# A change to a kernel

A Trainium2 kernel in raw Bass. Each change is traced through the code before it is run; then its result is given, and at the end why.

## The inputs

From the reference program:

~~~python
kernel_name = 'mk_decoder_postln_d2_seqx_r8_d598a5'
~~~

The reference program's inputs, by name, type and shape:

~~~text
x: float32 [32, 128, 128]
ctx_1024: float32 [32, 128, 128]
L0_attn_Wq: float32 [128, 128]
L0_attn_bq: float32 [128]
L0_attn_Wk: float32 [128, 128]
L0_attn_bk: float32 [128]
L0_attn_Wv: float32 [128, 128]
L0_attn_bv: float32 [128]
L0_attn_Wo: float32 [128, 128]
L0_attn_bo: float32 [128]
L0_attn_dist_scale: float32 []
L0_attn_W1: float32 [128, 512]
L0_attn_b1: float32 [512]
L0_attn_W2: float32 [512, 128]
L0_attn_b2: float32 [128]
L0_attn_ln1_g: float32 [128]
L0_attn_ln1_b: float32 [128]
L0_attn_ln2_g: float32 [128]
L0_attn_ln2_b: float32 [128]
L0_xattn_Wq: float32 [128, 128]
L0_xattn_bq: float32 [128]
L0_xattn_Wk: float32 [128, 128]
L0_xattn_bk: float32 [128]
L0_xattn_Wv: float32 [128, 128]
L0_xattn_bv: float32 [128]
L0_xattn_Wo: float32 [128, 128]
L0_xattn_bo: float32 [128]
L0_ffn_Wg: float32 [8, 128]
L0_ffn_W1: float32 [8, 256, 128]
L0_ffn_b1: float32 [8, 256]
L0_ffn_W2: float32 [8, 256, 128]
L0_ffn_b2: float32 [8, 256]
L0_ffn_W3: float32 [8, 128, 256]
L0_ffn_b3: float32 [8, 128]
L1_attn_w_qkv: float32 [128, 384]
L1_attn_w_proj: float32 [128, 128]
L1_attn_b_proj: float32 [128]
L1_xattn_Wi: float32 [128, 128]
L1_xattn_bi: float32 [128]
L1_xattn_Wg: float32 [128, 128]
L1_xattn_bg: float32 [128]
L1_xattn_A: float32 [128, 128]
L1_xattn_Bm: float32 [128, 128]
L1_xattn_Wo: float32 [128, 128]
L1_xattn_bo: float32 [128]
L1_xattn_decay: float32 [1, 16, 1]
L1_ffn_switch_w: float32 [128, 8]
L1_ffn_switch_b: float32 [8]
L1_ffn_w1: float32 [8, 128, 512]
L1_ffn_b1: float32 [8, 512]
L1_ffn_w2: float32 [8, 512, 128]
L1_ffn_b2: float32 [8, 128]
~~~

## The kernel

This version passes the check below. Parts that the changes do not touch are left out, as marked.

~~~python
from contextlib import ExitStack
import numpy as np
import concourse.bass as bass
from concourse import mybir
F32 = mybir.dt.float32
BF16 = mybir.dt.bfloat16
I32 = mybir.dt.int32
U32 = mybir.dt.uint32
ACT = mybir.ActivationFunctionType
ALU = mybir.AluOpType
AX = mybir.AxisListType
P = 128
BATCH = 32
SLOTS = 4
TURNS = BATCH // SLOTS
HEADS = 16
DH = P // HEADS
G = 4
VC = 32
SCALE = float(np.float32(1.0) / np.sqrt(np.float32(DH)))
EPS = 1e-5
MASKED = -1e30
WINDOW = 64
# ... lines 24 to 30 left out
class Chain:
    def __init__(self, eng, sem, turn, per_turn):
        self.eng, self.sem, self.turn, self.per_turn, self.count = eng, sem, turn, per_turn, 0
    def mark(self, ins):
        ins.then_inc(self.sem, 1)
        self.count += 1
        return self.sem, self.turn * self.per_turn + self.count
    def wait(self, step):
        self.eng.wait_ge(*step)
    def close(self):
        assert self.count == self.per_turn, f"per_turn should be {self.count}"
LEAD = 8
def give_leads(eng, ctx):
    for sem in ctx.led:
# ... lines 45 to 50 left out
    def sem(self, name, lead=0):
        self.sems.append(self.nc.alloc_semaphore(name))
        if lead:
            self.led.append(self.sems[-1])
        return self.sems[-1]
# ... lines 56 to 60 left out
def bcast(ap, n):
    return ap.unsqueeze(2).to_broadcast([ap.shape[0], ap.shape[1], n])
# ... lines 63 to 76 left out
def load_constants(nc, ctx, d):
    c = dict()
    loads = []
    def sb(name, shape, dt=F32):
        return ctx.enter_context(nc.sbuf_tensor("c_" + name, shape, dt))
    def packed(name, members):
        tile, at = sb(name, [P, sum(n for _, n in members)]), 0
# ... lines 84 to 94 left out
    c["bias0"] = sb("bias0", [P, HEADS, P])
# ... lines 96 to 135 left out
            nc.vector.scalar_tensor_tensor(out=c["bias0"][:], in0=repeat(c["dist"][:], HEADS), scalar=c["nds"][:],
                                           in1=c["bias0"][:], op0=ALU.mult, op1=ALU.add).then_inc(made, 1)
            dve.wait_ge(made, 1)
    return c
def norm_buffers(nc, ctx, tag, c):
    def sb(name, shape):
        return ctx.enter_context(nc.sbuf_tensor(f"{tag}_{name}", shape, F32))
# ... lines 143 to 145 left out
def dve_norm_begin(nc, dve, n, chain, src, src_step, gain=None):
# ... lines 147 to 161 left out
def dve_norm_end(nc, dve, n, chain, index, src, steps, dst, offset=None, free=None, done=None):
    steps = list(steps)
    dve.wait_ge(n["rstd_ready"], index + 1)
    for s in range(SLOTS):
        if free:
            free(s)
        if offset:
            chain.wait(steps[s])
            ins = nc.vector.scalar_tensor_tensor(out=dst[s], in0=src[s], scalar=n["rstd"][:, s:s + 1], in1=offset[s],
                                                 op0=ALU.mult, op1=ALU.add)
        else:
            ins = nc.vector.tensor_scalar(dst[s], src[s], n["mv"][:, s, 0:1], n["rstd"][:, s:s + 1],
                                          ALU.subtract, ALU.mult)
# ... lines 175 to 180 left out
def dve_norm(nc, dve, n, chain, index, src, src_step, dst, affine=None, free=None, done=None):
# ... lines 182 to 186 left out
    nc.gpsimd.tensor_tensor(n["rstd"][:], n["ve"][:], c["minus_half"][:], ALU.pow).then_inc(n["rstd_ready"], 1)
def banks(nc, ctx, tag):
    def by_slot(name):
        return [ctx.enter_context(nc.psum_tensor(f"{tag}_bank_{name}{s}", [P, 512], F32)) for s in range(SLOTS)]
    return dict(x=by_slot("x"), y=by_slot("y"))
LOGITS, COUNTS = 2, 3
def route_buffers(nc, ctx, tag, picks):
    def sb(name, shape, dt=F32):
        return ctx.enter_context(nc.sbuf_tensor(f"{tag}_{name}", shape, dt))
    def sem(name, lead=0):
        return ctx.sem(f"{tag}_{name}", lead)
    return dict(picks=picks, logits=sb("logits", [P, SLOTS, EXPERTS]), top=sb("top", [P, SLOTS, 8]),
                at=sb("at", [P, SLOTS, 8], U32), at_f=sb("at_f", [P, SLOTS, 8]),
# ... lines 200 to 216 left out
        for before in range(s):
# ... lines 218 to 222 left out
def dve_route(nc, dve, r, c, chain, turn, bank, gate_bias, kept):
# ... lines 224 to 231 left out
    else:
        step = chain.mark(nc.vector.tensor_tensor(r["logits"][:], logits, repeat(gate_bias[:], SLOTS), ALU.add))
# ... lines 234 to 244 left out
    for q in range(picks):
        step = chain.mark(nc.vector.tensor_tensor(r["hot"][q][:], repeat(c["iota8"][:], SLOTS),
# ... lines 247 to 265 left out
    step = chain.mark(nc.vector.tensor_tensor(r["place"][:], counts[:, 0:SLOTS, :], repeat(taken[:], SLOTS), ALU.add))
    chain.wait(step)
    after = chain.mark(nc.vector.tensor_tensor(taken[:], counts[:, SLOTS, :], taken[:], ALU.add))
# ... lines 269 to 281 left out
def pool_scatter(nc, pool, r, c, turn, src, dst):
    pool.wait_ge(r["rows_ready"], LEAD + turn + 1)
    stand_alone(pool, c)
    for s in range(SLOTS):
        for q in range(r["picks"]):
            nc.gpsimd.indirect_dma_start(out=dst, out_offset=bass.IndirectOffsetOnAxis(ap=r["row_u"][:, s, q:q + 1], axis=0),
                                         in_=src[s][:], in_offset=None).then_inc(r["scattered"][s], 16)
# ... lines 289 to 292 left out
def ring(nc, ctx, name, shape, n, dt=F32):
    return [ctx.enter_context(nc.sbuf_tensor(f"{name}_{k}", shape, dt)) for k in range(n)]
SHIFT = 4
FRAME = 2 * G
def at(tick, offset, count=BATCH):
    n, rest = divmod(tick - offset, FRAME)
    return n if rest == 0 and 0 <= n < count else None
# ... lines 300 to 302 left out
def unit_at(tick):
    frame, place = divmod(tick, FRAME)
    n = frame - SHIFT * (place // G)
    return (place // G, n, place % G) if 0 <= n < BATCH else None
ENCODE_TICKS = range(-10, FRAME * (BATCH + SHIFT) + 48)
UNIT_NUMBER = {tick: k for k, tick in enumerate(t for t in ENCODE_TICKS if unit_at(t))}
def turns(uses):
    return {use: k for k, use in enumerate(uses)}
VEC_TURNS = turns([("bias", 0)] + [use for tick in ENCODE_TICKS for use in (
# ... lines 312 to 318 stand in the diff
        def sem(name, lead=0):
            return ctx.sem("e_" + name, lead)
        def tiles(name, shape, n=2):
            return ring(nc, ctx, "e_" + name, shape, n)
        def bank(name):
            return ctx.enter_context(nc.psum_tensor(f"e_bank_{name}", [P, 512], F32))
        quad = ctx.enter_context(nc.psum_tensor("e_bank_scores", [P, G, 512], F32))
        turned_bank, mix_bank, vec_bank, act_bank = bank("turned"), bank("mix"), bank("vec"), bank("act")
        r = route_buffers(nc, ctx, "e", 2)
        kept = keep["route0"]
        xin, cin, xc = tiles("x_in", [P, P], 4), tiles("ctx_in", [P, P], 4), tiles("xT_ctxT", [P, 2 * P], 6)
        x_bo, x_ln2b, x1_b2, x2_bo = (tiles("x_bo", [P, P], 4), tiles("x_ln2b", [P, P], 5), tiles("x1_b2", [P, P], 3),
                                      tiles("x2_bo", [P, P], 4))
        qkk, q1 = tiles("q_k_k", [P, 3, P], 6), tiles("q1", [P, P])
        k_place = [tiles("k0_by_place", [P, G, P]), tiles("k1_by_place", [P, G, P])]
        va = [tiles("values0", [P, HEADS, VC], 3), tiles("values1", [P, HEADS, VC], 3)]
        nmax, sc, pr, pt = (tiles("neg_max", [P, G], 4), tiles("scores", [P, G, P], 4), tiles("probs", [P, G, P], 3),
                            tiles("probs_t", [P, G * P]))
        ot, rs, mix, mixT = tiles("mix_t", [P, G * P]), tiles("rsum", [P, HEADS]), tiles("mix", [P, P]), tiles("mixT", [P, P])
        sub1, sub2, sub3, sub4 = tiles("sub1", [P, P]), tiles("sub2", [P, P]), tiles("sub3", [P, P]), tiles("sub4", [P, P])
        x1, x1T, hid = tiles("x1", [P, P]), tiles("x1T", [P, P]), tiles("hidden", [P, FF1])
        x2, x3, xT23 = tiles("x2", [P, P]), tiles("x3", [P, P], 10), tiles("x2T_x3T", [P, 2, P], 7)
        stats, mv = tiles("stats", [P, 6], 8), tiles("mean_var", [P, 2], 8)
        ve, rstd = tiles("var_eps", [P, 1], 8), tiles("rstd", [P, 1], 8)
        bvT, bo = ctx.enter_context(nc.sbuf_tensor("e_bvT", [P, 2, P], F32)), ctx.enter_context(nc.sbuf_tensor("e_bo", [P, 2, P], F32))
        bias3 = ctx.enter_context(nc.sbuf_tensor("e_bias3", [P, 3], F32))
        x_loaded = [sem(f"x_loaded{k}") for k in range(4)]
        ctx_saved, x3_saved = [sem(f"ctx_saved{k}") for k in range(6)], [sem(f"x3_saved{k}") for k in range(10)]
        vec_written, vec_read, act_written, act_read = sem("vec_written"), sem("vec_read"), sem("act_written"), sem("act_read")
        x_summed, x1_b2_ready, x2_bo_ready, k0_ready, k1_ready = (
            sem("x_summed"), sem("x1_b2_ready"), sem("x2_bo_ready"), sem("k0_ready"), sem("k1_ready"))
# ... lines 350 to 356 stand in the diff
        @block.sync
        def _(sp):
            give_leads(sp, ctx)
            def load(n):
                if n >= 4:
                    sp.wait_ge(act_written, ACT_TURNS["x", n - 4] + 1)
                    sp.wait_ge(x_summed, n - 3)
                sp.dma_start(xin[n % 4][:], dram_tile(d["x"], n)).then_inc(x_loaded[n % 4], 16)
                sp.dma_start(cin[n % 4][:], dram_tile(d["ctx"], n)).then_inc(x_loaded[n % 4], 16)
            for n in range(4):
                load(n)
            sp.wait_ge(act_written, ACT_TURNS["x", 0] + 1)
            load_experts(sp, keep, experts0, d, ("m_wgv", "m_wd", "m_bgv", "m_bd"))
            for tick in ENCODE_TICKS:
                if (n := at(tick, -8)) is not None:
                    sp.wait_ge(act_read, ACT_TURNS["x", n] + 1)
                    sp.dma_start(dram_tile(scr["ctxT"], n), xc[n % 6][:, P:2 * P]).then_inc(ctx_saved[n % 6], 16)
                    if n + 4 < BATCH:
                        load(n + 4)
                if (n := at(tick, 51)) is not None:
                    sp.wait_ge(x3_ready, n + 1)
# ... lines 378 to 383 left out
        def _(pool):
            def power(kind, n):
                slot = 2 * kind + n % 2
                pool.wait_ge(var_ready[kind], n + 1)
                nc.gpsimd.tensor_tensor(rstd[slot][:], ve[slot][:], c["minus_half"][:, 0:1], ALU.pow).then_inc(rstd_ready[kind], 1)
            def by_place(att, n):
                nc.gpsimd.tensor_tensor(k_place[att][n % 2][:], repeat(qkk[n % 6][:, 1 + att, :], G), bcast(c["mask_q"][:], P), ALU.mult)\
                    .then_inc((k0_ready, k1_ready)[att], 1)
            for tick in ENCODE_TICKS:
                if (n := at(tick, -8)) is not None:
                    pool.wait_ge(x_loaded[n % 4], (n // 4) * 32 + 32)
                    if n == 0:
                        pool.wait_ge(vec_read, 1)
                    if n >= 4:
                        pool.wait_ge(vec_read, VEC_TURNS["wo0", n - 4] + 1)
                    nc.gpsimd.tensor_tensor(x_bo[n % 4][:], xin[n % 4][:], bo[:, 0, :], ALU.add)
                    if n >= 5:
                        pool.wait_ge(var_ready[2], n - 4)
                    nc.gpsimd.tensor_tensor(x_ln2b[n % 5][:], xin[n % 4][:], c["ln2_b"][:], ALU.add).then_inc(x_summed, 1)
                if (n := at(tick, -6)) is not None:
                    pool.wait_ge(vec_read, VEC_TURNS["qk", n] + 1)
                    if n >= 2:
                        pool.wait_ge(scores_done, UNIT_NUMBER[8 * n - 16] // G + 1)
                    by_place(0, n)
                if (n := at(tick, 26)) is not None:
                    pool.wait_ge(x2_ready, n + 1)
# ... lines 410 to 418 stand in the diff
                    nc.gpsimd.tensor_tensor(x1_b2[n % 3][:], x1[n % 2][:], c["a_b2"][:], ALU.add).then_inc(x1_b2_ready, 1)
                if (n := at(tick, 28)) is not None:
# ... lines 421 to 431 stand in the diff
                if (n := group_at(tick, 80)) is not None:
                    pool_scattered(pool, r, n // SLOTS)
        @block.tensor
        def _(pe):
            def turn(k):
                pe.wait_ge(probs_ready, k + 1)
                if k:
                    pe.wait_ge(probs_t_ready, k)
# ... lines 440 to 442 left out
            def weigh(att, n, g, k):
                pe.wait_ge(probs_t_ready, k + 1)
                if g == 0:
                    pe.wait_ge(act_read, ACT_TURNS["q1v1" if att else "v0", n] + 1)
                    if k:
                        pe.wait_ge(mix_copied, k // G)
                for j in range(G):
                    last = nc.tensor.matmul(mix_bank[32 * j:32 * j + VC, g * P:(g + 1) * P], lhsT=va[att][n % 3][:, G * g + j, :],
                                            rhs=pt[k % 2][:, j * P:(j + 1) * P], start=True, stop=True)
                last.then_inc(mixed, 1)
            def window(k, g):
                if k >= G:
                    pe.wait_ge(bank_read, k - G + g + 1)
                nc.tensor.matmul(quad[:, g, :], lhsT=c["ident_bf"][:], rhs=repeat(c["window_bf"][:], G), start=True, stop=False)
            def scores(att, n, k):
                if att:
                    pe.wait_ge(k1_ready, n + 1)
                    pe.wait_ge(act_read, ACT_TURNS["q1v1", n] + 1)
                else:
                    pe.wait_ge(k0_ready, n + 1)
                    if k:
                        pe.wait_ge(bank_read, k)
                for g in range(G):
                    rows = slice(32 * g, 32 * g + 32)
                    q = q1[n % 2][rows, :] if att else qkk[n % 6][rows, 0, :]
                    last = nc.tensor.matmul(quad[:, g, :], lhsT=q, rhs=k_place[att][n % 2][rows, :, :].rearrange("p j u -> p (j u)"),
                                            start=not att, stop=True)
                last.then_inc(scores_done, 1)
            def vec_free(name, n):
                pe.wait_ge(vec_read, VEC_TURNS[name, n])
            def act_free(name, n):
                pe.wait_ge(act_read, ACT_TURNS[name, n])
            nc.tensor.transpose(act_bank[:, 0:P], c["a_bv"][:], c["ident"][:])
            nc.tensor.transpose(act_bank[:, P:2 * P], c["x_bv"][:], c["ident"][:]).then_inc(act_written, 1)
            pe.wait_ge(act_read, 1)
            nc.tensor.matmul(vec_bank[:, 0:P], lhsT=bvT[:, 0, :], rhs=c["a_wo"][:], start=True, stop=True)
            nc.tensor.matmul(vec_bank[:, P:2 * P], lhsT=bvT[:, 1, :], rhs=c["x_wo"][:], start=True, stop=True).then_inc(vec_written, 1)
            pe.wait_ge(buffers_set, 2)
            for tick in ENCODE_TICKS:
                place = tick % FRAME
                if place % G == 1 and unit_at(tick - 2):
                    weigh(*unit_at(tick - 2), UNIT_NUMBER[tick - 2])
                if unit_at(tick - 1):
# ... lines 486 to 496 stand in the diff
                    pe.wait_ge(act_read, ACT_TURNS["x", n] + 1)
                    vec_free("qk", n)
                    nc.tensor.matmul(vec_bank[:, 0:P], lhsT=c["a_wq"][:], rhs=xc[n % 6][:, 0:P], start=True, stop=True)
# ... lines 500 to 527 stand in the diff
                        pe.wait_ge(x2_ready, n + 1)
                        last = nc.tensor.transpose(act_bank[:, 0:P], x2[n % 2][:], c["ident"][:])
                    if n >= 3:
                        pe.wait_ge(x3_ready, n - 2)
                        last = nc.tensor.transpose(act_bank[:, P:2 * P], x3[(n - 3) % 10][:], c["ident"][:])
                    last.then_inc(act_written, 1)
                if (n := at(tick, 43)) is not None:
                    pe.wait_ge(mix_copied, UNIT_NUMBER[8 * n + 36] // G + 1)
                    vec_free("back1", n)
                    for k in range(G):
                        last = nc.tensor.transpose(vec_bank[:, k * P:(k + 1) * P], ot[1][:, k * P:(k + 1) * P], c["ident"][:])
                    last.then_inc(vec_written, 1)
                if (n := at(tick, 20)) is not None:
                    pe.wait_ge(act_read, ACT_TURNS["hidden", n] + 1)
                    vec_free("w2", n)
                    for k in range(FF1 // P):
                        last = nc.tensor.matmul(vec_bank[:, 0:P], lhsT=hid[n % 2][:, k * P:(k + 1) * P], rhs=c["a_w2"][:, k, :],
                                                start=k == 0, stop=k == FF1 // P - 1)
                    last.then_inc(vec_written, 1)
                if (n := at(tick, 28)) is not None:
                    pe.wait_ge(act_read, ACT_TURNS["x2x3", n] + 1)
                    nc.tensor.matmul(act_bank[:, 0:P], lhsT=c["x_wq"][:], rhs=xT23[n % 7][:, 0, :], start=True, stop=True)
                    nc.tensor.matmul(act_bank[:, P:2 * P], lhsT=xc[n % 6][:, P:2 * P], rhs=c["x_wv"][:], start=True, stop=True)\
                        .then_inc(act_written, 1)
                if (n := group_at(tick, 61)) is not None:
                    pe.wait_ge(act_read, ACT_TURNS["x2x3", n + 3] + 1)
# ... lines 554 to 557 left out
                    last.then_inc(vec_written, 1)
# ... lines 559 to 578 left out
                if (n := at(tick, 46)) is not None:
                    pe.wait_ge(act_read, ACT_TURNS["mix1", n] + 1)
                    vec_free("wo1", n)
                    nc.tensor.matmul(vec_bank[:, 0:P], lhsT=mixT[1][:], rhs=c["x_wo"][:], start=True, stop=True)\
                        .then_inc(vec_written, 1)
                if (n := at(tick, 15)) is not None:
                    pe.wait_ge(x1_ready, n + 1)
                    act_free("x1", n)
                    nc.tensor.transpose(act_bank[:, 0:P], x1[n % 2][:], c["ident"][:]).then_inc(act_written, 1)
                if (n := at(tick, 7)) is not None:
                    pe.wait_ge(mix_copied, UNIT_NUMBER[8 * n] // G + 1)
# ... lines 590 to 592 left out
                    last.then_inc(vec_written, 1)
        @block.scalar
        def _(act):
            def read(name, n):
                act.wait_ge(act_written, ACT_TURNS[name, n] + 1)
            read("bias", 0)
            nc.scalar.activation(bvT[:].rearrange("p a t -> p (a t)"), act_bank[:, 0:2 * P], ACT.Copy).then_inc(act_read, 1)
            act.wait_ge(buffers_set, 2)
            for tick in ENCODE_TICKS:
                for att, offset in ((0, 6), (1, 42)):
                    if (n := at(tick, offset)) is not None:
                        act.wait_ge(mixed, UNIT_NUMBER[tick - 6] + G)
                        nc.scalar.activation(ot[att][:], mix_bank[:], ACT.Copy).then_inc(mix_copied, 1)
                if unit_at(tick):
                    k = UNIT_NUMBER[tick]
                    if unit_at(tick)[0]:
                        act.wait_ge(bank_read, k + 1)
                        nc.scalar.activation(pr[k % 3][:], sc[k % 4][:], ACT.Exp).then_inc(probs_ready, 1)
                    else:
                        act.wait_ge(max_ready, k + 1)
                        for j in range(G):
# ... lines 614 to 627 stand in the diff
                                                    bias=c["a_b1"][:, k:k + 1])
                    last.then_inc(act_read, 1)
                if (n := at(tick, 28, BATCH + 3)) is not None:
                    read("x2x3", n)
                    both = slice(0 if n < BATCH else 1, 2 if n >= 3 else 1)
                    nc.scalar.activation(xT23[n % 7][:, both, :], act_bank[:, 0:2 * P].rearrange("p (a t) -> p a t", t=P)[:, both, :],
                                         ACT.Copy).then_inc(act_read, 1)
                if (n := at(tick, 29)) is not None:
                    read("q1v1", n)
                    nc.scalar.activation(q1[n % 2][:], act_bank[:, 0:P], ACT.Identity, bias=c["x_bq"][:])
                    nc.scalar.activation(va[1][n % 3][:, :, 0:DH], act_bank[:, P:2 * P].rearrange("p (h d) -> p h d", d=DH), ACT.Copy)\
                        .then_inc(act_read, 1)
                if (n := at(tick, 46)) is not None:
                    read("mix1", n)
                    nc.scalar.activation(mixT[1][:], act_bank[:, 0:P], ACT.Copy).then_inc(act_read, 1)
                if (n := at(tick, -9)) is not None:
                    read("x", n)
                    if n >= 6:
                        act.wait_ge(ctx_saved[n % 6], n // 6 * 16)
                    nc.scalar.activation(xc[n % 6][:], act_bank[:, 0:2 * P], ACT.Copy).then_inc(act_read, 1)
                if (n := at(tick, 16)) is not None:
                    read("x1", n)
                    nc.scalar.activation(x1T[n % 2][:], act_bank[:, 0:P], ACT.Copy).then_inc(act_read, 1)
                if unit_at(tick - 1):
                    k = UNIT_NUMBER[tick - 1]
# ... lines 653 to 657 left out
        def _(dve):
# ... lines 659 to 662 left out
            nc.vector.tensor_copy(kept["taken"][:], c["row_base"][:])
            for k, name in enumerate(("a_bq", "a_bk", "x_bk")):
                nc.vector.tensor_copy(bias3[:, k:k + 1], c[name][:])
            dve.wait_ge(buffers_set, 1)
            for k in range(3):
                nc.vector.memset(va[0][k][:, :, DH:DH + 1], 1.0)
                last = nc.vector.memset(va[1][k][:, :, DH:DH + 1], 1.0)
            last.then_inc(buffers_set, 1)
            dve.wait_ge(buffers_set, 2)
# ... lines 672 to 695 stand in the diff
            def of_turn(big, i, q):
                return big[:, i * SLOTS:(i + 1) * SLOTS, q:q + 1].rearrange("p n o -> p (n o)")
            def picked(n):
                i, wide = n // SLOTS, [P, SLOTS, EXPERTS]
                read("logits", n)
                if i:
                    dve.wait_ge(r["ex_ready"], i)
                nc.vector.tensor_copy(r["logits"][:], vec_bank[:, 0:SLOTS * EXPERTS].rearrange("p (s e) -> p s e", e=EXPERTS))\
                    .then_inc(vec_read, 1)
                dve.wait_ge(vec_read, VEC_TURNS["logits", n] + 1)
                stand_alone(dve, c)
                steps = [chain.mark(nc.vector.max(r["top"][:, s, :], r["logits"][:, s, :])) for s in range(SLOTS)]
                for s in range(SLOTS):
                    chain.wait(steps[s])
                    stand_alone(dve, c)
                    step = chain.mark(nc.vector.max_index(r["at"][:, s, :], r["top"][:, s, :], r["logits"][:, s, :]))
                nc.vector.tensor_tensor(r["gap"][:], r["top"][:], r["top"][:, :, 0:1].to_broadcast(wide), ALU.subtract)\
                    .then_inc(r["gap_ready"], 1)
                chain.wait(step)
                chain.wait(chain.mark(nc.vector.tensor_copy(r["at_f"][:], r["at"][:])))
                for q in range(2):
                    step = chain.mark(nc.vector.tensor_tensor(r["hot"][q][:], repeat(c["iota8"][:], SLOTS),
                                                              r["at_f"][:, :, q:q + 1].to_broadcast(wide), ALU.is_equal))
                chain.wait(step)
                nc.vector.tensor_tensor(r["any"][:], r["hot"][0][:], r["hot"][1][:], ALU.add).then_inc(r["hot_ready"], 1)
            def placed(n):
                i, taken = n // SLOTS, kept["taken"]
                dve.wait_ge(r["ex_ready"], i + 1)
                den = chain.mark(nc.vector.tensor_scalar_add(r["den"][:], r["ex"][:, :, 1], 1.0))
                read("counts", n)
                counts = vec_bank[:, 0:(SLOTS + 1) * EXPERTS].rearrange("p (s e) -> p s e", e=EXPERTS)
                place = chain.mark(nc.vector.tensor_tensor(r["place"][:], counts[:, 0:SLOTS, :], repeat(taken[:], SLOTS), ALU.add))
                chain.wait(den)
                den = chain.mark(nc.vector.reciprocal(r["den"][:], r["den"][:]))
                chain.wait(place)
                nc.vector.tensor_tensor(taken[:], counts[:, SLOTS, :], taken[:], ALU.add).then_inc(vec_read, 1)
                steps = [chain.mark(nc.vector.tensor_tensor(r["put"][q][:], r["hot"][q][:], r["place"][:], ALU.mult)) for q in range(2)]
                chain.wait(den)
                stand_alone(dve, c)
                nc.vector.tensor_copy(of_turn(kept["weights"], i, 0), r["den"][:])
                nc.vector.tensor_tensor(of_turn(kept["weights"], i, 1), r["den"][:], r["ex"][:, :, 1], ALU.mult)
                for q in range(2):
                    chain.wait(steps[q])
                    step = chain.mark(nc.vector.reduce_sum(of_turn(kept["rows"], i, q), r["put"][q][:], AX.X))
                chain.wait(step)
# ... lines 741 to 747 stand in the diff
            for tick in ENCODE_TICKS:
                if unit_at(tick):
                    (att, n, g), k = unit_at(tick), UNIT_NUMBER[tick]
                    bank = quad[:, g, :].rearrange("p (j u) -> p j u", j=G)
                    dve.wait_ge(scores_done, k // G + 1)
                    if k >= 4:
# ... lines 754 to 800 stand in the diff
                if (n := group_at(tick, 62)) is not None:
# ... lines 802 to 817 stand in the diff
            return ctx.enter_context(nc.sbuf_tensor(f"{tag}_{name}", shape, dt))
        def sem(name, lead=0):
            return ctx.sem(f"{tag}_{name}", lead)
        tiles, picks = kept["tiles"], kept["picks"]
        need_f, need_i, need = sb("need_f", [P, EXPERTS]), sb("need_i", [P, EXPERTS], I32), sb("need", [P, EXPERTS])
        pad_f, pad = sb("pad_f", [P, EXPERTS]), sb("pad", [P, EXPERTS], U32)
        end, last = sb("end", [P, EXPERTS]), sb("last", [P, 1])
        tile, past = sb("tile", [P, tiles]), sb("past", [P, tiles, EXPERTS])
        weighed, expert, first = sb("weighed", [P, tiles, EXPERTS]), sb("expert", [P, tiles]), sb("first", [P, tiles])
# ... lines 827 to 880 left out
def expert_buffers(nc, ctx, tag, down):
    def sb(name, shape):
        return ctx.enter_context(nc.sbuf_tensor(name + tag, shape, F32))
# ... lines 884 to 891 left out
def phase_experts(nc, c, keep, kept, e, tag, gated, sorted_rows, out_rows, loaded):
    with Phase(nc) as ctx:
        def sb(name, shape, dt=F32):
            return [ctx.enter_context(nc.sbuf_tensor(f"{tag}_{name}{s}", shape, dt)) for s in range(SLOTS)]
        def sem(name, lead=0):
            return ctx.sem(f"{tag}_{name}", lead)
        wide = [ctx.enter_context(nc.psum_tensor(f"{tag}_wide{s}", [P, FF1], F32)) for s in range(SLOTS)]
        turned_rows, sums = ([ctx.enter_context(nc.psum_tensor(f"{tag}_{name}{s}", [P, 512], F32)) for s in range(2)]
                             for name in ("turned_rows", "sums"))
        hidden = FF0 if gated else FF1
# ... lines 902 to 1057 left out
def gather_buffers(nc, ctx, tag, picks, sets=1):
    def sb(name, shape, dt=F32):
        return [ctx.enter_context(nc.sbuf_tensor(f"{tag}_{name}{h}", shape, dt)) for h in range(sets)]
# ... lines 1061 to 1065 left out
def pool_gather(nc, pool, g, c, kept, turn, src, h=0):
# ... lines 1067 to 1079 left out
def phase_decode(nc, c, d, keep, scr, xT_all, experts1):
    with Phase(nc) as ctx:
        def sem(name):
            return ctx.sem("d_" + name)
        def tiles(name, shape, n=2):
            return ring(nc, ctx, "d_" + name, shape, n)
        def bank(name):
            return ctx.enter_context(nc.psum_tensor(f"d_bank_{name}", [P, 512], F32))
        route = keep["route0"]
        quad = ctx.enter_context(nc.psum_tensor("d_bank_scores", [P, G, 512], F32))
        turned_bank, mix_bank, vec_bank, act_bank = bank("turned"), bank("mix"), bank("vec"), bank("act")
        y = [tiles("first", [P, P], 4), tiles("second", [P, P], 4)]
        x3, sub4, x4, x4T, x4_bo = (tiles("x3", [P, P], 4), tiles("sub4", [P, P]), tiles("x4", [P, P]), tiles("x4T", [P, P]),
                                    tiles("x4_bo", [P, P], 7))
        halves, qk, k_place, va = (tiles("halves", [P, G, P]), tiles("q_k_rotated", [P, 2, P]), tiles("k_by_place", [P, G, P]),
                                   tiles("values", [P, HEADS, VC], 4))
        nmax, sc, pr, pt = (tiles("neg_max", [P, G], 4), tiles("scores", [P, G, P], 4), tiles("probs", [P, G, P], 3),
                            tiles("probs_t", [P, G * P]))
        ot, rs, mix, mixT = tiles("mix_t", [P, G * P]), tiles("rsum", [P, HEADS]), tiles("mix", [P, P]), tiles("mixT", [P, P])
        sub5, x5 = tiles("sub5", [P, P]), tiles("x5", [P, P])
        stats, mv = tiles("stats", [P, 6], 4), tiles("mean_var", [P, 2], 8)
        ve, rstd = tiles("var_eps", [P, 1], 8), tiles("rstd", [P, 1], 8)
# ... lines 1102 to 1109 left out
        mix_copied, mix_back, rsum_ready, mix_scaled, mix_turned, mixT_ready, attn_done = (
# ... lines 1111 to 1166 left out
        def _(pe):
            def mask(b, g):
                nc.tensor.matmul(quad[:, g, :], lhsT=c["ident_bf"][:], rhs=repeat(c["causal_bf"][:], G), start=True, stop=False)
            def scores(b):
                pe.wait_ge(k_ready, b + 1)
                for g in range(G):
                    rows = slice(32 * g, 32 * g + 32)
                    last = nc.tensor.matmul(quad[:, g, :], lhsT=qk[b % 2][rows, 0, :],
                                            rhs=k_place[b % 2][rows, :, :].rearrange("p j u -> p (j u)"), start=False, stop=True)
                last.then_inc(scores_done, 1)
# ... lines 1177 to 1295 left out
        def _(dve):
# ... lines 1297 to 1304 left out
            for tick in TICKS:
                if 0 <= tick < UNITS_ALL:
                    b, g = divmod(tick, G)
                    dve.wait_ge(scores_done, b + 1)
                    bank = quad[:, g, :].rearrange("p (j u) -> p j u", j=G)
# ... lines 1310 to 1390 left out
def phase_recurrent(nc, c, d, scr, xT_all, states):
    with Phase(nc) as ctx:
        def sb(name, shape, dt=F32):
            return ctx.enter_context(nc.sbuf_tensor("n_" + name, shape, dt))
        def sem(name, lead=0):
            return ctx.sem("n_" + name, lead)
# ... lines 1397 to 1559 left out
def phase_project(nc, c, d, scr, keep, xT_all, states):
    with Phase(nc) as ctx:
        def sb(name, shape, dt=F32):
            return ctx.enter_context(nc.sbuf_tensor(f"p_{name}", shape, dt))
        def sem(name, lead=0):
            return ctx.sem("p_" + name, lead)
        out_bank, sub_bank, x6_bank, logits_bank, counts_bank = (
            ctx.enter_context(nc.psum_tensor(f"p_bank_{name}", [P, 512], F32)) for name in ("out", "sub", "x6", "logits", "counts"))
# ... lines 1568 to 1579 left out
        def slot(bank, s):
# ... lines 1581 to 1656 left out
        def _(dve):
            sub_all = [slot(sub_bank, s) for s in range(SLOTS)]
            def sums(i, chain):
                dve.wait_ge(out_done, i + 1)
                nc.vector.scalar_tensor_tensor(out=subT[:], in0=out_bank[:].rearrange("p (s t) -> p s t", t=P), scalar=bo[:],
                                               in1=xT_all[:, bass.ds(i * SLOTS, SLOTS), :], op0=ALU.add, op1=ALU.add)\
                    .then_inc(subT_ready, 1)
                return dve_norm_begin(nc, dve, nrm, chain, sub_all, [(sub_done, i + 1)] * SLOTS)
# ... lines 1665 to 1687 left out
def phase_finish(nc, c, keep, scr, out):
    with Phase(nc) as ctx:
        def sb(name, shape, dt=F32):
            return [ctx.enter_context(nc.sbuf_tensor(f"f_{name}{s}", shape, dt)) for s in range(SLOTS)]
        def sem(name, lead=0):
            return ctx.sem("f_" + name, lead)
# ... lines 1694 to 1698 left out
        joined, x7_ready, dve_step = sem("joined"), sem("x7_ready", LEAD), sem("dve_step")
# ... lines 1700 to 1755 left out
def lay_out(inputs):
# ... lines 1757 to 1765 left out
    out = dict(
# ... lines 1767 to 1770 left out
        window=np.where(np.abs(t[:, None] - t[None, :]) <= WINDOW, 0.0, MASKED).astype(np.float32),
# ... lines 1772 to 1783 left out
        ln1_g=f["L0_attn_ln1_g"], ln1_b=f["L0_attn_ln1_b"], ln2_g=f["L0_attn_ln2_g"], ln2_b=f["L0_attn_ln2_b"],
        x_wq=con(f["L0_xattn_Wq"].T), x_wk=con(f["L0_xattn_Wk"].T), x_wv=con(f["L0_xattn_Wv"].T),
        x_wo=con(f["L0_xattn_Wo"].T), x_bq=f["L0_xattn_bq"], x_bk=f["L0_xattn_bk"], x_bv=f["L0_xattn_bv"],
        x_bo=f["L0_xattn_bo"], gate0=con(f["L0_ffn_Wg"].T),
# ... lines 1788 to 1808 left out
    out.update(matrices=matrices, rows=rows)
    return {k: con(v) for k, v in out.items()}
def keep_buffers(nc, ctx):
    def sb(name, shape, dt=F32):
        return ctx.enter_context(nc.sbuf_tensor("keep_" + name, shape, dt))
# ... lines 1814 to 1858 left out
~~~

## The check

Each version is built for the chip and then run in the instruction-level simulator with its race detector on. The run must end, and the outputs must be finite and agree with the reference within bounds. A version can fail by a data race, a semaphore race, a deadlock, NaN or inf, wrong values, a read of memory that it has not written, or a refusal by the build. The simulator fills memory that was never written with NaN and refuses most reads of bytes that still belong to an earlier tile. The race detector takes semaphore waits and drains, with what follows from them, as order. Queue order serves between TensorE's matmuls and transposes, except in the row-tile case below; on another engine it does not order a compute instruction's write after an earlier compute instruction's read, whatever the distance. It also counts as data races, when nothing orders them, two engines on one PSUM bank and 32-partition quadrant, reads included; two matmuls from different row tiles of one tiling mode into one bank and quadrant; and two Pool instructions in which different Q7 cores both read or both write the same 16 partitions, the cores being counted from each operand's start partition. A wait on an engine's compute instruction covers its earlier compute instructions. Most reads of SBUF or PSUM bytes last written under another tensor's name are refused, padding included.

## Change 1, to the kernel above

~~~diff
--- before.py
+++ after.py
@@ -312,7 +312,7 @@
     ("qk", at(tick, -8)), ("wo0", at(tick, 10)), ("back1", at(tick, 43)), ("w2", at(tick, 20)), ("logits", group_at(tick, 61)),
     ("counts", group_at(tick, 69)), ("wo1", at(tick, 46)), ("back0", at(tick, 7))) if use[1] is not None])
 ACT_TURNS = turns([("bias", 0)] + [use for tick in ENCODE_TICKS for use in (
-    ("v0", at(tick, -8)), ("mix0", at(tick, 9)), ("hidden", at(tick, 18)), ("x2x3", at(tick, 27, BATCH + 3)), ("q1v1", at(tick, 28)),
+    ("mix0", at(tick, 8)), ("hidden", at(tick, 17)), ("v0", at(tick, -6)), ("x2x3", at(tick, 27, BATCH + 3)), ("q1v1", at(tick, 28)),
     ("mix1", at(tick, 45)), ("x", at(tick, -10)), ("x1", at(tick, 15))) if use[1] is not None])
 def phase_encode(nc, c, d, scr, keep, experts0):
     with Phase(nc) as ctx:
@@ -350,7 +350,8 @@
         scores_done, max_ready, bank_read, probs_ready, probs_turned, probs_t_ready, mixed, mix_copied = (
             sem("scores_done"), sem("max_ready"), sem("bank_read"), sem("probs_ready"), sem("probs_turned"),
             sem("probs_t_ready"), sem("mixed"), sem("mix_copied"))
-        rsum_ready, x1_ready, x2_ready, x3_ready = sem("rsum_ready"), sem("x1_ready"), sem("x2_ready"), sem("x3_ready")
+        rsum_ready, x1_ready, x2_ready, x3_ready = ([sem("rsum0_ready"), sem("rsum1_ready")], sem("x1_ready"), sem("x2_ready"),
+                                                    sem("x3_ready"))
         var_ready, rstd_ready = [sem(f"var{k}_ready") for k in range(4)], [sem(f"rstd{k}_ready") for k in range(4)]
         links, buffers_set = sem("links"), sem("buffers_set")
         block = ctx.enter_context(nc.Block())
@@ -410,9 +411,9 @@
                     if n >= 4:
                         pool.wait_ge(vec_read, VEC_TURNS["wo1", n - 4] + 1)
                     nc.gpsimd.tensor_tensor(x2_bo[n % 4][:], x2[n % 2][:], bo[:, 1, :], ALU.add).then_inc(x2_bo_ready, 1)
-                if (n := at(tick, 11)) is not None:
+                if (n := at(tick, 12)) is not None:
                     power(0, n)
-                if (n := at(tick, 13)) is not None:
+                if (n := at(tick, 14)) is not None:
                     pool.wait_ge(x1_ready, n + 1)
                     if n >= 3:
                         pool.wait_ge(vec_read, VEC_TURNS["w2", n - 3] + 1)
@@ -421,11 +422,11 @@
                     if n >= 2:
                         pool.wait_ge(scores_done, UNIT_NUMBER[8 * n + 20] // G + 1)
                     by_place(1, n)
-                if (n := at(tick, 21)) is not None:
+                if (n := at(tick, 23)) is not None:
                     power(1, n)
-                if (n := at(tick, 47)) is not None:
+                if (n := at(tick, 48)) is not None:
                     power(3, n)
-                if (n := at(tick, 23)) is not None:
+                if (n := at(tick, 25)) is not None:
                     power(2, n)
                 if (n := group_at(tick, 71)) is not None:
                     pool_scatter(nc, pool, r, c, n // SLOTS, [x3[(n - 3 + s) % 10] for s in range(SLOTS)], scr["sorted0"])
@@ -486,11 +487,6 @@
                     turn(UNIT_NUMBER[tick - 1])
                 if place % G != 1 and unit_at(tick - 2):
                     weigh(*unit_at(tick - 2), UNIT_NUMBER[tick - 2])
-                if place == 3 and unit_at(tick + 1):
-                    k = UNIT_NUMBER[tick + 1]
-                    window(k, 2)
-                    window(k, 3)
-                    scores(1, unit_at(tick + 1)[1], k)
                 if place == 7 and unit_at(tick + 1):
                     scores(0, unit_at(tick + 1)[1], UNIT_NUMBER[tick + 1])
                 if (n := at(tick, -8)) is not None:
@@ -500,28 +496,31 @@
                     nc.tensor.matmul(vec_bank[:, P:2 * P], lhsT=c["a_wk"][:], rhs=xc[n % 6][:, 0:P], start=True, stop=True)
                     nc.tensor.matmul(vec_bank[:, 2 * P:3 * P], lhsT=c["x_wk"][:], rhs=xc[n % 6][:, P:2 * P], start=True, stop=True)\
                         .then_inc(vec_written, 1)
-                    act_free("v0", n)
-                    nc.tensor.matmul(act_bank[:, 0:P], lhsT=xc[n % 6][:, 0:P], rhs=c["a_wv"][:], start=True, stop=True)\
-                        .then_inc(act_written, 1)
-                if (n := at(tick, 9)) is not None:
+                if (n := at(tick, 8)) is not None:
                     pe.wait_ge(vec_read, VEC_TURNS["back0", n] + 1)
                     act_free("mix0", n)
                     nc.tensor.transpose(act_bank[:, 0:P], mix[0][:], c["ident"][:]).then_inc(act_written, 1)
-                if (n := at(tick, 10)) is not None:
-                    pe.wait_ge(act_read, ACT_TURNS["mix0", n] + 1)
-                    vec_free("wo0", n)
-                    nc.tensor.matmul(vec_bank[:, 0:P], lhsT=mixT[0][:], rhs=c["a_wo"][:], start=True, stop=True)\
-                        .then_inc(vec_written, 1)
-                if (n := at(tick, 18)) is not None:
+                if (n := at(tick, 17)) is not None:
                     pe.wait_ge(act_read, ACT_TURNS["x1", n] + 1)
                     act_free("hidden", n)
                     for k in range(FF1 // P):
                         last = nc.tensor.matmul(act_bank[:, k * P:(k + 1) * P], lhsT=c["a_w1"][:, k * P:(k + 1) * P],
                                                 rhs=x1T[n % 2][:], start=True, stop=True)
                     last.then_inc(act_written, 1)
+                if (n := at(tick, 10)) is not None:
+                    pe.wait_ge(act_read, ACT_TURNS["mix0", n] + 1)
+                    vec_free("wo0", n)
+                    nc.tensor.matmul(vec_bank[:, 0:P], lhsT=mixT[0][:], rhs=c["a_wo"][:], start=True, stop=True)\
+                        .then_inc(vec_written, 1)
                 if place == 2 and unit_at(tick + 2):
-                    window(UNIT_NUMBER[tick + 2], 0)
-                    window(UNIT_NUMBER[tick + 2], 1)
+                    k = UNIT_NUMBER[tick + 2]
+                    for g in range(G):
+                        window(k, g)
+                    scores(1, unit_at(tick + 2)[1], k)
+                if (n := at(tick, -6)) is not None:
+                    act_free("v0", n)
+                    nc.tensor.matmul(act_bank[:, 0:P], lhsT=xc[n % 6][:, 0:P], rhs=c["a_wv"][:], start=True, stop=True)\
+                        .then_inc(act_written, 1)
                 if (n := at(tick, 27, BATCH + 3)) is not None:
                     act_free("x2x3", n)
                     if n < BATCH:
@@ -614,14 +613,14 @@
                             last = nc.scalar.activation(pr[k % 3][:, j, :], sc[k % 4][:, j, :], ACT.Exp, bias=nmax[k % 4][:, j:j + 1],
                                                         scale=1.0)
                         last.then_inc(probs_ready, 1)
-                if (n := at(tick, -7)) is not None:
+                if (n := at(tick, -5)) is not None:
                     read("v0", n)
                     nc.scalar.activation(va[0][n % 3][:, :, 0:DH], act_bank[:, 0:P].rearrange("p (h d) -> p h d", d=DH), ACT.Copy)\
                         .then_inc(act_read, 1)
-                if (n := at(tick, 10)) is not None:
+                if (n := at(tick, 9)) is not None:
                     read("mix0", n)
                     nc.scalar.activation(mixT[0][:], act_bank[:, 0:P], ACT.Copy).then_inc(act_read, 1)
-                if (n := at(tick, 19)) is not None:
+                if (n := at(tick, 18)) is not None:
                     read("hidden", n)
                     for k in range(FF1 // P):
                         last = nc.scalar.activation(hid[n % 2][:, k * P:(k + 1) * P], act_bank[:, k * P:(k + 1) * P], ACT.Relu,
@@ -672,24 +671,28 @@
             chain = Chain(dve, links, 0, 0)
             def read(name, n):
                 dve.wait_ge(vec_written, VEC_TURNS[name, n] + 1)
-            def statistics(kind, n, src):
+            def spread(kind, n, src):
                 slot = 2 * kind + n % 2
-                chain.wait(chain.mark(nc.vector.bn_stats(stats[slot][:], src)))
-                mean = chain.mark(nc.vector.bn_aggr(mv[slot][:], stats[slot][:]))
-                chain.wait(mean)
+                return chain.mark(nc.vector.bn_stats(stats[slot][:], src))
+            def mean(kind, n, after):
+                slot = 2 * kind + n % 2
+                chain.wait(after)
+                return chain.mark(nc.vector.bn_aggr(mv[slot][:], stats[slot][:]))
+            def variance(kind, n, after):
+                slot = 2 * kind + n % 2
+                chain.wait(after)
                 nc.vector.tensor_scalar_add(ve[slot][:], mv[slot][:, 1:2], EPS).then_inc(var_ready[kind], 1)
-            def joined(name, n, out, residual):
+            def joined(name, n, out, residual, ready):
                 read(name, n)
+                dve.wait_ge(ready, n + 1)
                 nc.vector.tensor_tensor(out, vec_bank[:, 0:P], residual, ALU.add).then_inc(vec_read, 1)
-                dve.wait_ge(vec_read, VEC_TURNS[name, n] + 1)
+            def sums(att, n):
+                read(f"back{att}", n)
+                nc.vector.reciprocal(rs[att][:], vec_bank[:].rearrange("p (h c) -> p h c", c=VC)[:, :, DH]).then_inc(rsum_ready[att], 1)
             def scaled(att, n):
-                read(f"back{att}", n)
+                dve.wait_ge(rsum_ready[att], n + 1)
                 if n:
                     dve.wait_ge(act_read, ACT_TURNS[f"mix{att}", n - 1] + 1)
-                heads = vec_bank[:].rearrange("p (g j c) -> p g j c", c=VC, j=G)
-                nc.vector.reciprocal(rs[att][:], vec_bank[:].rearrange("p (h c) -> p h c", c=VC)[:, :, DH]).then_inc(rsum_ready, 1)
-                rsums[0] += 1
-                dve.wait_ge(rsum_ready, rsums[0])
                 nc.vector.tensor_tensor(mix[att][:].rearrange("p (h d) -> p h d", d=DH),
                                         vec_bank[:].rearrange("p (h c) -> p h c", c=VC)[:, :, 0:DH],
                                         bcast(rs[att][:], DH), ALU.mult).then_inc(vec_read, 1)
@@ -741,7 +744,6 @@
                 dve.wait_ge(r["rows_free"], LEAD + i * SLOTS)
                 stand_alone(dve, c)
                 nc.vector.tensor_copy(r["row_u"][:], kept["rows"][:, i * SLOTS:(i + 1) * SLOTS, :]).then_inc(r["rows_ready"], 1)
-            rsums = [0]
             read("bias", 0)
             nc.vector.tensor_tensor(bo[:, 0, :], vec_bank[:, 0:P], c["a_bo"][:], ALU.add)
             nc.vector.tensor_tensor(bo[:, 1, :], vec_bank[:, P:2 * P], c["x_bo"][:], ALU.add).then_inc(vec_read, 1)
@@ -754,47 +756,94 @@
                         dve.wait_ge(probs_ready, k - 3)
                     if att:
                         nc.vector.tensor_reduce(nmax[k % 4][:], bank, AX.X, ALU.max, negate=True).then_inc(max_ready, 1)
+                    else:
+                        nc.vector.tensor_tensor(sc[k % 4][:], bank, c["bias0"][:, G * g:G * g + G, :], ALU.add).then_inc(bank_read, 1)
+                if (n := at(tick, 8)) is not None:
+                    sums(0, n)
+                if (n := at(tick, 24)) is not None:
+                    dve.wait_ge(rstd_ready[1], n + 1)
+                    chain.wait(gained2)
+                    shaped = chain.mark(nc.vector.scalar_tensor_tensor(
+                        out=sub3[n % 2][:], in0=sub2[n % 2][:], scalar=rstd[2 + n % 2][:], in1=x_ln2b[n % 5][:],
+                        op0=ALU.mult, op1=ALU.add))
+                if (n := at(tick, 48)) is not None:
+                    mean3 = mean(3, n, spread3)
+                if (n := at(tick, 25)) is not None:
+                    mean2 = mean(2, n, spread2)
+                if (n := at(tick, -6)) is not None:
+                    read("qk", n)
+                    nc.vector.tensor_tensor(qkk[n % 6][:], vec_bank[:, 0:3 * P].rearrange("p (a t) -> p a t", t=P), bcast(bias3[:], P),
+                                            ALU.add).then_inc(vec_read, 1)
+                if (n := at(tick, 11)) is not None:
+                    joined("wo0", n, sub1[n % 2][:], x_bo[n % 4][:], x_summed)
+                if (n := at(tick, 12)) is not None:
+                    mean0 = mean(0, n, spread0)
+                if (n := at(tick, 44)) is not None:
+                    sums(1, n)
+                if (n := at(tick, 13)) is not None:
+                    chain.wait(mean0)
+                    gained = chain.mark(nc.vector.scalar_tensor_tensor(
+                        out=sub1[n % 2][:], in0=sub1[n % 2][:], scalar=mv[n % 2][:, 0:1], in1=c["ln1_g"][:],
+                        op0=ALU.subtract, op1=ALU.mult))
+                if (n := at(tick, 22)) is not None:
+                    dve.wait_ge(vec_read, VEC_TURNS["w2", n] + 1)
+                    spread1 = spread(1, n, sub2[n % 2][:])
+                if (n := at(tick, 47)) is not None:
+                    joined("wo1", n, sub4[n % 2][:], x2_bo[n % 4][:], x2_bo_ready)
+                if (n := at(tick, 23)) is not None:
+                    variance(1, n, mean1)
+                if unit_at(tick):
+                    (att, n, g), k = unit_at(tick), UNIT_NUMBER[tick]
+                    bank = quad[:, g, :].rearrange("p (j u) -> p j u", j=G)
+                    if att:
                         dve.wait_ge(max_ready, k + 1)
                         nc.vector.tensor_tensor(sc[k % 4][:], bank, bcast(nmax[k % 4][:], P), ALU.add).then_inc(bank_read, 1)
                     else:
-                        nc.vector.tensor_tensor(sc[k % 4][:], bank, c["bias0"][:, G * g:G * g + G, :], ALU.add).then_inc(bank_read, 1)
                         dve.wait_ge(bank_read, k + 1)
                         nc.vector.tensor_reduce(nmax[k % 4][:], sc[k % 4][:], AX.X, ALU.max, negate=True).then_inc(max_ready, 1)
                 if (n := at(tick, 8)) is not None:
                     scaled(0, n)
-                if (n := at(tick, 49)) is not None:
+                if (n := at(tick, 24)) is not None:
+                    chain.wait(shaped)
+                    spread2 = spread(2, n, sub3[n % 2][:])
+                if (n := at(tick, 48)) is not None:
+                    variance(3, n, mean3)
+                if (n := at(tick, 25)) is not None:
+                    variance(2, n, mean2)
+                if (n := at(tick, 50)) is not None:
                     dve.wait_ge(rstd_ready[3], n + 1)
                     if n >= 10:
                         dve.wait_ge(x3_saved[n % 10], n // 10 * 16)
                         dve.wait_ge(r["rows_free"], LEAD + n - 9)
                     nc.vector.tensor_scalar(x3[n % 10][:], sub4[n % 2][:], mv[6 + n % 2][:, 0:1], rstd[6 + n % 2][:],
                                             ALU.subtract, ALU.mult).then_inc(x3_ready, 1)
-                if (n := at(tick, -6)) is not None:
-                    read("qk", n)
-                    nc.vector.tensor_tensor(qkk[n % 6][:], vec_bank[:, 0:3 * P].rearrange("p (a t) -> p a t", t=P), bcast(bias3[:], P),
-                                            ALU.add).then_inc(vec_read, 1)
                 if (n := at(tick, 26)) is not None:
                     dve.wait_ge(rstd_ready[2], n + 1)
                     nc.vector.tensor_scalar(x2[n % 2][:], sub3[n % 2][:], mv[4 + n % 2][:, 0:1], rstd[4 + n % 2][:],
                                             ALU.subtract, ALU.mult).then_inc(x2_ready, 1)
                 if (n := at(tick, 11)) is not None:
-                    joined("wo0", n, sub1[n % 2][:], x_bo[n % 4][:])
-                    statistics(0, n, sub1[n % 2][:])
-                    gained = chain.mark(nc.vector.scalar_tensor_tensor(
-                        out=sub1[n % 2][:], in0=sub1[n % 2][:], scalar=mv[n % 2][:, 0:1], in1=c["ln1_g"][:],
-                        op0=ALU.subtract, op1=ALU.mult))
+                    dve.wait_ge(vec_read, VEC_TURNS["wo0", n] + 1)
+                    spread0 = spread(0, n, sub1[n % 2][:])
                 if (n := at(tick, 44)) is not None:
                     scaled(1, n)
-                if (n := at(tick, 13)) is not None:
+                if (n := at(tick, 12)) is not None:
+                    variance(0, n, mean0)
+                if (n := at(tick, 21)) is not None:
+                    joined("w2", n, sub2[n % 2][:], x1_b2[n % 3][:], x1_b2_ready)
+                if (n := at(tick, 14)) is not None:
                     dve.wait_ge(rstd_ready[0], n + 1)
                     chain.wait(gained)
                     if n >= 2:
                         dve.wait_ge(x1_b2_ready, n - 1)
                     nc.vector.scalar_tensor_tensor(out=x1[n % 2][:], in0=sub1[n % 2][:], scalar=rstd[n % 2][:], in1=c["ln1_b"][:],
                                                    op0=ALU.mult, op1=ALU.add).then_inc(x1_ready, 1)
-                if (n := at(tick, 21)) is not None:
-                    joined("w2", n, sub2[n % 2][:], x1_b2[n % 3][:])
-                    statistics(1, n, sub2[n % 2][:])
+                if (n := at(tick, 22)) is not None:
+                    mean1 = mean(1, n, spread1)
+                if (n := at(tick, 47)) is not None:
+                    dve.wait_ge(vec_read, VEC_TURNS["wo1", n] + 1)
+                    spread3 = spread(3, n, sub4[n % 2][:])
+                if (n := at(tick, 23)) is not None:
+                    chain.wait(mean1)
                     gained2 = chain.mark(nc.vector.scalar_tensor_tensor(
                         out=sub2[n % 2][:], in0=sub2[n % 2][:], scalar=mv[2 + n % 2][:, 0:1], in1=c["ln2_g"][:],
                         op0=ALU.subtract, op1=ALU.mult))
@@ -802,16 +851,6 @@
                     picked(n)
                 if (n := group_at(tick, 70)) is not None:
                     placed(n)
-                if (n := at(tick, 47)) is not None:
-                    joined("wo1", n, sub4[n % 2][:], x2_bo[n % 4][:])
-                    statistics(3, n, sub4[n % 2][:])
-                if (n := at(tick, 23)) is not None:
-                    dve.wait_ge(rstd_ready[1], n + 1)
-                    chain.wait(gained2)
-                    chain.wait(chain.mark(nc.vector.scalar_tensor_tensor(
-                        out=sub3[n % 2][:], in0=sub2[n % 2][:], scalar=rstd[2 + n % 2][:], in1=x_ln2b[n % 5][:],
-                        op0=ALU.mult, op1=ALU.add)))
-                    statistics(2, n, sub3[n % 2][:])
 def phase_table(nc, c, kept, tag, sorted_rows):
     with Phase(nc) as ctx:
         def sb(name, shape, dt=F32):
~~~

### Trace

1. Hunks in order.
- `ACT_TURNS`: mix0 at 8, hidden at 17, v0 at -6; this sets the order for `act_bank`, `act_written` and `act_read`.
- `rsum_ready` becomes two semaphores.
- Pool: power(0) 12, x1_b2 14, power(1) 23, power(3) 48, power(2) 25.
- PE: all four windows and `scores(1)` go to place 2 for tick+2; v0, mix0 and hidden move; wo0 now follows hidden.
- ACT: v0 -5, mix0 9, hidden 18.
- DVE: `statistics` splits into `spread`, `mean`, `variance`; `joined` gains a `ready` wait; `sums` splits from `scaled`; the tick loop has two halves; x3 moves to 50, x1 to 14, shaped to 24.

2. Does the `act_bank` order agree on all sides? Modulo 8 the PE writes fall at mix0 0, hidden 1, v0 2, x2x3 3, q1v1 4, mix1 5, x 6, x1 7. All are distinct, so the tuple order within a tick is immaterial. ACT reads each one tick later: 1, 2, 3, 4, 5, 6, 7, 0. The PE writes sit at the same ticks as the table (`at(tick, 8)`, 17, -6). For n=0, x is at -10 and v0 at -6, both inside `ENCODE_TICKS`. The counts agree.

3. Does `vec_bank` still agree? Writes are at qk 0, wo0 2, back1 3, w2 4, logits/counts 5, wo1 6, back0 7. DVE increments `vec_read` at qk 2, wo0 3, back1 4, w2 5, logits/counts 6, wo1 7, back0 0. Each tick has one kind, so swapping halves cannot reorder them. `group_at` is left out, but its offsets are unchanged.

4. Can the windows deadlock? At place 2, tick T, `window(k, 3)` waits `bank_read >= k-G+3+1`, the unit at T+1. For frame 4, k=20, so it needs 20, which is unit 19 at tick 35, while PE stands at tick 34. DVE must finish tick 34 and start 35. In tick 34 it needs qk (PE place 0), `rstd_ready[3]` (Pool 48) and `rstd_ready[2]` (Pool 25), none behind the windows. At 35 the first-half add needs `scores_done` from place 7 and `probs_ready >= 16`, ACT unit 15 of the previous frame. The att 0 add itself increments `bank_read` in the first half, before `joined("wo0")`. wo0 also precedes the windows on PE. No cycle forms.

5. In frames 32 to 35 only att 1 units exist, so k-G+g is the previous att 1 group, read a frame earlier. Frames 0 to 3 have no windows. A middle frame repeats step 4.

6. PSUM in `quad`: each window waits for the `bank_read` of the unit that used its bank. For att 0 the only reader of the bank is the add that increments. For att 1 the reduce comes before the incrementing add on DVE, and a wait covers earlier instructions. Window g starts bank g with `start=True` and its score follows with `start=not att`, each in its own bank; no other group opens there between. The full-row window and the 32-row scores are not row tiles of one mode.

7. Are the operands of `scores(1, n)` ready a tick sooner? It runs at 8n+34. It waits `k1_ready` n+1 (Pool 8n+28) and `act_read` q1v1 (ACT 8n+29). Both lines remain.

8. Other PE waits on the same tick. At place 0, mix0 waits for `scaled(0)` and for ACT's x1 read; ACT needs only `max_ready` from the DVE second half, before `scaled`. At place 1, hidden waits for ACT's mix0 read, which needs DVE's reduce of that tick and PE's place 0. At place 2, v0 waits for ACT's hidden read; ACT there also waits `mixed` for units T-6 to T-3, whose weighs ran by T-1. At place 7, `scores(0)` waits for the bank_read of the same tick; `joined("wo1")` now comes ahead of it on DVE, but wo1 was issued at place 6. None loops.

9. v0 data: `va[0][n % 3]` is rewritten at ACT 8n-5; its last readers, weigh(0, n-3), end by PE 8n-19, before the v0 matmul whose `act_written` ACT awaits. The first reader at 8n+2 waits `ACT_TURNS["v0", n] + 1`. `xc[n % 6]` is rewritten only at 8n+39. `mixT[0]`, `hid` and `x1T` rewrites follow a later `act_written` in the same way.

10. Could `rs[att]` race? `sums(0, n)` overwrites what `scaled(0, n-1)` read on DVE, and queue order does not serve there. `read("back0", n)` awaits a PE write made after `vec_free("back0", n)`, which contains the `vec_read` of that `scaled`. Ordered. `scaled` waits `rsum_ready[att] >= n+1`; each semaphore gets one increment per n from DVE alone.

11. The kind 0 norm for n=0: tick 11 first half writes `sub1[0]`; second half waits vec_read and runs `spread0`; tick 12 `mean0` waits it, `variance` waits `mean0`; Pool power at 12; tick 13 `gained` overwrites `sub1` after `chain.wait(mean0)`, and bn_stats was awaited before the aggregate; tick 14 waits `rstd_ready[0]` and `gained`. Each Python name is set before its use and lives under 8 ticks.

12. Kinds 1 to 3. Kind 1: w2 joined at 21, spread waits vec_read at 22, mean 22, variance 23 first half, `gained2` 23 after mean1, power 23, `shaped` 24 after `gained2`. Kind 2: spread waits `shaped` at 24, mean and variance 25, power 25, x2 at 26. Kind 3: 47, 48, power 48, x3 at 50. Every read after a write has its wait. PE's transposes at 8m+27 take x2(m) from 26 and x3(m-3) from 8m+26.

13. Writes after older reads: `sub1[n%2]` at 8n+11 against x1(n-2) at 8n-2 passes through x1_ready, PE's transpose, hidden, w2 and the DVE read at 8n+5. `sub3` and `mv` kind 2 against x2(n-2) at 8n+10 pass through PE 8n+11 and w2 read at 8n+21. `sub2` against `shaped(n-2)` is closed by `chain.wait(shaped)`. `sub4` and `mv` kind 3 against x3(n-2) at 8n+34 pass through PE's `x3_ready` wait at 8n+35 and the w2 read at 8n+37. `ve` follows `rstd_ready`; `rstd` rewrites follow a later `var_ready`. `stats` follows the awaited mean.

14. `sc` and `nmax`: the `probs_ready, k - 3` wait stays in the first half before either write. ACT raised it after `max_ready` or `bank_read` of unit k-4, so DVE's own reads are covered. The second half waits `bank_read` or `max_ready` k+1.

15. Residuals: `x_summed`, `x1_b2_ready` and `x2_bo_ready` are raised by Pool at -8, 14 and 26, well before the joins at 11, 21 and 47. x_bo precedes x_ln2b on Pool and the wait covers it. Pool's releases (`wo0`, `w2`, `wo1`, `var_ready[2]`) still follow the DVE reads. No shape or operand memory changes; one semaphore is added, and the printed lines do not give the total.

16. Weighing: no fault is found. The riskiest access is the early `window(k, 3)` and `scores(1)` into banks DVE is still reading; `pe.wait_ge(bank_read, k - G + g + 1)` closes it, and the first-half increment keeps it free of a cycle. The forecast is that the version will pass.

Verdict before the run: it passes the check (chance of passing: 87 in 100).

### Result

The version passed the check. It also gave the right result on a Trainium2 chip.

## Why change 1 passed

A near version failed with a data race:

~~~text
RaceCondition: Single-core race (core 0)
READ(e_x1_b2_0) without proper synchronization with prior op WRITE(e_x1_b2_0) which is Pool instruction #16, but this READ is only synchronized with Pool instructions through #15.
Prior Instruction I-400 :  PL TensorTensor wait:S[e_x1_ready]>=1 out=[dt.float32@e_x1_b2_0_set:[[128, 128], [1, 128]]] in=[dt.float32@e_x1_0_set:[[128, 128], [1, 128]], dt.float32@c_rows_set+256:[[1377, 128], [1, 128]]] op=AluOpType.add  update:S[e_x1_b2_ready]++1
[cut]
~~~

From that version to this one:

~~~diff
--- before.py
+++ after.py
@@ -683,6 +683,7 @@
                 chain.wait(after)
                 nc.vector.tensor_scalar_add(ve[slot][:], mv[slot][:, 1:2], EPS).then_inc(var_ready[kind], 1)
-            def joined(name, n, out, residual):
+            def joined(name, n, out, residual, ready):
                 read(name, n)
+                dve.wait_ge(ready, n + 1)
                 nc.vector.tensor_tensor(out, vec_bank[:, 0:P], residual, ALU.add).then_inc(vec_read, 1)
             def sums(att, n):
@@ -775,5 +776,5 @@
                                             ALU.add).then_inc(vec_read, 1)
                 if (n := at(tick, 11)) is not None:
-                    joined("wo0", n, sub1[n % 2][:], x_bo[n % 4][:])
+                    joined("wo0", n, sub1[n % 2][:], x_bo[n % 4][:], x_summed)
                 if (n := at(tick, 12)) is not None:
                     mean0 = mean(0, n, spread0)
@@ -789,5 +790,5 @@
                     spread1 = spread(1, n, sub2[n % 2][:])
                 if (n := at(tick, 47)) is not None:
-                    joined("wo1", n, sub4[n % 2][:], x2_bo[n % 4][:])
+                    joined("wo1", n, sub4[n % 2][:], x2_bo[n % 4][:], x2_bo_ready)
                 if (n := at(tick, 23)) is not None:
                     variance(1, n, mean1)
@@ -829,5 +830,5 @@
                     variance(0, n, mean0)
                 if (n := at(tick, 21)) is not None:
-                    joined("w2", n, sub2[n % 2][:], x1_b2[n % 3][:])
+                    joined("w2", n, sub2[n % 2][:], x1_b2[n % 3][:], x1_b2_ready)
                 if (n := at(tick, 14)) is not None:
                     dve.wait_ge(rstd_ready[0], n + 1)
~~~

The weakest place is the residual read in `joined("w2", n, ...)` at tick 8n+21. Pool writes `x1_b2` at 8n+14, and the DVE block itself otherwise waits on nothing from Pool; a tick number orders nothing.

`dve.wait_ge(ready, n + 1)` with `x1_b2_ready` closes it. In the version before the change, turn 0 was covered by accident: at tick 21 the DVE ran the x1 block of turn 1 before `joined`. Its `rstd_ready[0]` wait needed `power(0, 1)`, which Pool issued at tick 19, after `x1_b2(0)` at 13. Now x1 of turn 1 falls at tick 22, behind the join. From turn 1 on, the x2 block's `rstd_ready[2]` wait at 8n+18 covers `power(2, n-1)` at 8n+17, later than that turn's `x1_b2` on Pool, so only turn 0 is bare.

The near version lacked the wait. Its message names `e_x1_b2_0` and a Pool write waiting `e_x1_ready` >= 1, which is turn 0, with the read synchronized only through Pool #15 and not #16. The printed part of the message does not name the reader; the DVE add in `joined` is the only printed reader of `x1_b2`, and the wait put before it removed the fault. The deciding rule comes from the check's statement and the message: a wait on an engine's compute instruction covers its earlier compute instructions, not later ones.

The trace in hindsight. The forecast was right. Two name a wait that is not there. In step 4, tick 34 has no `rstd_ready[3]` wait, since the x3 block first runs at tick 50. In step 13, the `w2` read at 8n+37 belongs to turn n+2 and does not exist for n = 30 and 31; there the `wo1` read at 8n+47, whose matmul follows PE's `x3_ready` wait, gives the order. Step 15 decided it, naming `x1_b2_ready` for the join at 21, but it argued that Pool raises it "well before the joins", which is a tick distance; the order comes from the new wait, and the step did not see that turn 0 has no other. Step 16 instead ranked `window(k, 3)` as riskiest. The pass settles, for the simulator, the doubts about `quad` and the norm chain. Step 3 rested on the left-out `group_at`, and step 15 left the semaphore total open.

To carry over. When a software-pipelined block is moved or split, check for each operand from another engine whether a neighbouring block's wait was what ordered it, and test the first turn, where earlier turns' waits do not exist.
